# Phase 1 start-up: first-block value outputs staged in the rotary-table space, earlier row gathers, and leading high-by-high matmuls

A Trainium2 kernel in raw Bass, reviewed for correctness before it was run.

## The reference

~~~python
import numpy as np
import jax
import jax.numpy as jnp
def _softmax(x, axis=-1):
    return jax.nn.softmax(x, axis=axis)
def _gelu(x):
    return jax.nn.gelu(x, approximate=True)
def _silu(x):
    return jax.nn.silu(x)
def _sigmoid(x):
    return jax.nn.sigmoid(x)
def _layernorm(x, axis=-1, eps=1e-05):
    m = jnp.mean(x, axis=axis, keepdims=True)
    v = jnp.var(x, axis=axis, keepdims=True)
    return (x - m) / jnp.sqrt(v + eps)
def _scatter_add(tgt, idx, src, axis=0):
    return tgt.at[idx].add(src)
def _segment_sum(src, seg, n):
    return jax.ops.segment_sum(src, seg, n)
kernel_name = 'mk_decoder_preln_d1_seqx_r8_0a733c'
def setup_inputs(seed: int=0):
    np.random.seed(seed)
    _w = jnp.asarray
    def _rec_inputs():
        import jax
        import jax.numpy as jnp
        _rk = jax.random.key(seed)
        x = -0.0003929 + 0.9999 * jax.random.normal(jax.random.fold_in(_rk, 1), (32, 64, 512), jnp.float32)
        _lenS = 64 - jax.random.randint(jax.random.fold_in(_rk, 7), (32,), 0, max(1, 64 // 4) + 1, jnp.int32)
        _lenS2 = 64 - jax.random.randint(jax.random.fold_in(_rk, 8), (32,), 0, max(1, 64 // 4) + 1, jnp.int32)
        _ctx_4096P = jax.random.normal(jax.random.fold_in(_rk, 11), (32, 16, 512), jnp.float32)
        _ctx_4096c = jax.random.dirichlet(jax.random.fold_in(_rk, 511), 0.3 * jnp.ones((16,), jnp.float32), (32, 64))
        _ctx_4096t = jnp.einsum('bsk,bkd->bsd', _ctx_4096c, _ctx_4096P)
        _ctx_4096t = _ctx_4096t * jax.lax.rsqrt(jnp.mean(jnp.square(_ctx_4096t)) + 1e-12) * 0.953939
        ctx_4096 = 2.81802e-05 + 1.00001 * (_ctx_4096t + 0.3 * jax.random.normal(jax.random.fold_in(_rk, 611), (32, 64, 512), jnp.float32))
        pos_BxS2 = jnp.broadcast_to(jnp.arange(64, dtype=jnp.int32), (32, 64))
        _validS = jnp.arange(64)[None, :] < _lenS[:, None]
        _validS2 = jnp.arange(64)[None, :] < _lenS2[:, None]
        _causal = jnp.tril(jnp.ones((64, 64), dtype=bool))
        mask_BxSxS2_ik0 = jnp.where(jnp.broadcast_to(_validS2[:, None, :], (32, 64, 64)), 0, 1).astype(jnp.int32)
        return (x, ctx_4096, pos_BxS2, mask_BxSxS2_ik0)
    x, ctx_4096, pos_BxS2, mask_BxSxS2_ik0 = _rec_inputs()
    def _L0_attn_setup():
        import jax, jax.numpy as jnp
        import numpy as np
        HIDDEN = 512
        HEADS = 32
        D_K = HIDDEN // HEADS
        key = jax.random.key(seed)
        ks = jax.random.split(key, 5)
        scale = 1.0 / np.sqrt(HIDDEN)
        x = jax.random.normal(ks[0], (2, 256, HIDDEN), dtype=jnp.float32)
        w_q = jax.random.uniform(ks[1], (HIDDEN, HIDDEN), jnp.float32, -scale, scale)
        w_k = jax.random.uniform(ks[2], (HIDDEN, HIDDEN), jnp.float32, -scale, scale)
        w_v = jax.random.uniform(ks[3], (HIDDEN, HIDDEN), jnp.float32, -scale, scale)
        w_o = jax.random.uniform(ks[4], (HIDDEN, HIDDEN), jnp.float32, -scale, scale)
        return {'x': x, 'w_q': w_q, 'w_k': w_k, 'w_v': w_v, 'w_o': w_o}
    _L0_attn_all = _L0_attn_setup()
    _L0_attn_in = {k: v for k, v in _L0_attn_all.items() if k in ('w_q', 'w_k', 'w_v', 'w_o')}
    del _L0_attn_all
    def _L0_xattn_setup():
        import jax, jax.numpy as jnp
        import numpy as np
        B, S, E = (2, 256, 512)
        H, KVH, D = (32, 8, 128)
        GROUPS = H // KVH
        MAX_POS = 512
        ROPE_THETA = 10000.0
        def _rope_tables(max_pos, dim, theta):
            inv_freq = 1.0 / theta ** (jnp.arange(0, dim, 2, dtype=jnp.float32) / dim)
            t = jnp.arange(max_pos, dtype=jnp.float32)
            freqs = jnp.einsum('i,j->ij', t, inv_freq)
            emb = jnp.concatenate([freqs, freqs], axis=-1)
            return (jnp.cos(emb), jnp.sin(emb))
        def _rotate_half(x):
            x1, x2 = (x[..., :x.shape[-1] // 2], x[..., x.shape[-1] // 2:])
            return jnp.concatenate([-x2, x1], axis=-1)
        key = jax.random.key(seed)
        ks = jax.random.split(key, 8)
        scale_w = 1.0 / np.sqrt(E)
        query = jax.random.normal(ks[0], (B, S, E), dtype=jnp.float32)
        k_in = jax.random.normal(ks[1], (B, S, E), dtype=jnp.float32)
        v_in = jax.random.normal(ks[2], (B, S, E), dtype=jnp.float32)
        position_ids = jnp.broadcast_to(jnp.arange(S, dtype=jnp.int64), (B, S))
        src_mask = jnp.tril(jnp.ones((S, S), dtype=jnp.int32))
        src_mask = jnp.broadcast_to(src_mask, (B, S, S))
        Wq = jax.random.normal(ks[3], (E, H * D), dtype=jnp.float32) * scale_w
        Wk = jax.random.normal(ks[4], (E, KVH * D), dtype=jnp.float32) * scale_w
        Wv = jax.random.normal(ks[5], (E, KVH * D), dtype=jnp.float32) * scale_w
        Wo = jax.random.normal(ks[6], (H * D, E), dtype=jnp.float32) * scale_w
        return {'query': query, 'key': k_in, 'value': v_in, 'position_ids': position_ids, 'src_mask': src_mask, 'Wq': Wq, 'Wk': Wk, 'Wv': Wv, 'Wo': Wo}
    _L0_xattn_all = _L0_xattn_setup()
    _L0_xattn_in = {k: v for k, v in _L0_xattn_all.items() if k in ('Wq', 'Wk', 'Wv', 'Wo')}
    del _L0_xattn_all
    def _L0_ffn_setup():
        import jax, jax.numpy as jnp
        import numpy as np
        B, T, D_IN, D_OUT = (8, 256, 512, 512)
        N_LORAS, RANK = (16, 32)
        SCALING = 1.0
        key = jax.random.key(seed)
        ks = jax.random.split(key, 8)
        std = 1.0 / D_IN ** 0.5
        x = jax.random.normal(ks[0], (B, T, D_IN), dtype=jnp.float32)
        idx = jax.random.randint(ks[1], (B,), 0, N_LORAS)
        gate = jax.nn.one_hot(idx, N_LORAS, dtype=jnp.float32)
        kernel = jax.random.normal(ks[2], (D_IN, D_OUT), dtype=jnp.float32) * std
        bias = jnp.zeros((D_OUT,), dtype=jnp.float32)
        lora_A = jax.random.normal(ks[3], (N_LORAS, RANK, D_IN), dtype=jnp.float32) * std
        lora_B = jax.random.normal(ks[4], (N_LORAS, D_OUT, RANK), dtype=jnp.float32) * 0.01
        lora_A_shared = jax.random.normal(ks[5], (RANK, D_IN), dtype=jnp.float32) * std
        lora_B_shared = jax.random.normal(ks[6], (D_OUT, RANK), dtype=jnp.float32) * 0.01
        return {'x': x, 'gate': gate, 'kernel': kernel, 'bias': bias, 'lora_A': lora_A, 'lora_B': lora_B, 'lora_A_shared': lora_A_shared, 'lora_B_shared': lora_B_shared}
    _L0_ffn_all = _L0_ffn_setup()
    _L0_ffn_in = {k: v for k, v in _L0_ffn_all.items() if k in ('gate', 'kernel', 'bias', 'lora_A', 'lora_B', 'lora_A_shared', 'lora_B_shared')}
    del _L0_ffn_all
    return {'x': x, 'ctx_4096': ctx_4096, 'pos_BxS2': pos_BxS2, 'mask_BxSxS2_ik0': mask_BxSxS2_ik0, 'L0_attn_w_q': _L0_attn_in['w_q'], 'L0_attn_w_k': _L0_attn_in['w_k'], 'L0_attn_w_v': _L0_attn_in['w_v'], 'L0_attn_w_o': _L0_attn_in['w_o'], 'L0_xattn_Wq': _L0_xattn_in['Wq'], 'L0_xattn_Wk': _L0_xattn_in['Wk'], 'L0_xattn_Wv': _L0_xattn_in['Wv'], 'L0_xattn_Wo': _L0_xattn_in['Wo'], 'L0_ffn_gate': _L0_ffn_in['gate'], 'L0_ffn_kernel': _L0_ffn_in['kernel'], 'L0_ffn_bias': _L0_ffn_in['bias'], 'L0_ffn_lora_A': _L0_ffn_in['lora_A'], 'L0_ffn_lora_B': _L0_ffn_in['lora_B'], 'L0_ffn_lora_A_shared': _L0_ffn_in['lora_A_shared'], 'L0_ffn_lora_B_shared': _L0_ffn_in['lora_B_shared']}
def reference(x, ctx_4096, pos_BxS2, mask_BxSxS2_ik0, L0_attn_w_q, L0_attn_w_k, L0_attn_w_v, L0_attn_w_o, L0_xattn_Wq, L0_xattn_Wk, L0_xattn_Wv, L0_xattn_Wo, L0_ffn_gate, L0_ffn_kernel, L0_ffn_bias, L0_ffn_lora_A, L0_ffn_lora_B, L0_ffn_lora_A_shared, L0_ffn_lora_B_shared):
    import jax
    import jax.numpy as jnp
    def _L0_attn_ref(x, w_q, w_k, w_v, w_o):
        import jax, jax.numpy as jnp
        import numpy as np
        HIDDEN = 512
        HEADS = 32
        D_K = HIDDEN // HEADS
        B, S, _ = x.shape
        def proj(w):
            y = jnp.einsum('bsd,ed->bse', x, w)
            return y.reshape(B, S, HEADS, D_K).transpose(0, 2, 1, 3)
        q, k, v = (proj(w_q), proj(w_k), proj(w_v))
        scores = jnp.einsum('bhqd,bhkd->bhqk', q, k) / jnp.sqrt(jnp.float32(D_K))
        attn = jax.nn.softmax(scores, axis=-1)
        out = jnp.einsum('bhqk,bhkd->bhqd', attn, v)
        out = out.transpose(0, 2, 1, 3).reshape(B, S, HIDDEN)
        return jnp.einsum('bse,oe->bso', out, w_o)
    def _L0_xattn_ref(query, key, value, position_ids, src_mask, Wq, Wk, Wv, Wo):
        import jax, jax.numpy as jnp
        import numpy as np
        B, S, E = (2, 256, 512)
        H, KVH, D = (32, 8, 128)
        GROUPS = H // KVH
        MAX_POS = 512
        ROPE_THETA = 10000.0
        def _rope_tables(max_pos, dim, theta):
            inv_freq = 1.0 / theta ** (jnp.arange(0, dim, 2, dtype=jnp.float32) / dim)
            t = jnp.arange(max_pos, dtype=jnp.float32)
            freqs = jnp.einsum('i,j->ij', t, inv_freq)
            emb = jnp.concatenate([freqs, freqs], axis=-1)
            return (jnp.cos(emb), jnp.sin(emb))
        def _rotate_half(x):
            x1, x2 = (x[..., :x.shape[-1] // 2], x[..., x.shape[-1] // 2:])
            return jnp.concatenate([-x2, x1], axis=-1)
        nb, q_len, _ = query.shape
        q = (query @ Wq).reshape(nb, q_len, H, D).transpose(0, 2, 1, 3)
        k = (key @ Wk).reshape(nb, q_len, KVH, D).transpose(0, 2, 1, 3)
        v = (value @ Wv).reshape(nb, q_len, KVH, D).transpose(0, 2, 1, 3)
        cos_t, sin_t = _rope_tables(MAX_POS, D, ROPE_THETA)
        cos = cos_t[position_ids][:, None]
        sin = sin_t[position_ids][:, None]
        q = q * cos + _rotate_half(q) * sin
        k = k * cos + _rotate_half(k) * sin
        k = jnp.repeat(k, GROUPS, axis=1)
        v = jnp.repeat(v, GROUPS, axis=1)
        scores = jnp.einsum('bhqd,bhkd->bhqk', q, k) / jnp.sqrt(jnp.float32(D))
        mask = src_mask[:, None]
        scores = jnp.where(mask == 0, jnp.float32(-1000000000.0), scores)
        attn = jax.nn.softmax(scores, axis=-1)
        x = jnp.einsum('bhqk,bhkd->bhqd', attn, v)
        x = x.transpose(0, 2, 1, 3).reshape(nb, q_len, H * D)
        return x @ Wo
    def _L0_ffn_ref(x, gate, kernel, bias, lora_A, lora_B, lora_A_shared, lora_B_shared):
        import jax, jax.numpy as jnp
        import numpy as np
        B, T, D_IN, D_OUT = (8, 256, 512, 512)
        N_LORAS, RANK = (16, 32)
        SCALING = 1.0
        base_out = jnp.matmul(x, kernel) + bias
        b = gate.shape[0]
        x_flat = x.reshape(b, -1, x.shape[-1])
        A_eff = jnp.einsum('bn,nri->bri', gate, lora_A)
        B_eff = jnp.einsum('bn,nor->bor', gate, lora_B)
        Ax = jnp.einsum('bri,bti->btr', A_eff, x_flat)
        delta_flat = jnp.einsum('bor,btr->bto', B_eff, Ax)
        Ax_s = jnp.einsum('ri,bti->btr', lora_A_shared, x_flat)
        delta_flat = delta_flat + jnp.einsum('or,btr->bto', lora_B_shared, Ax_s)
        delta = delta_flat.reshape(x.shape[:-1] + (kernel.shape[-1],))
        return base_out + (SCALING * delta).astype(base_out.dtype)
    x = x + _L0_attn_ref(_layernorm(x, axis=-1), L0_attn_w_q, L0_attn_w_k, L0_attn_w_v, L0_attn_w_o)
    x = x + _L0_xattn_ref(_layernorm(x, axis=-1), ctx_4096, ctx_4096, pos_BxS2, mask_BxSxS2_ik0, L0_xattn_Wq, L0_xattn_Wk, L0_xattn_Wv, L0_xattn_Wo)
    x = x + _L0_ffn_ref(_layernorm(x, axis=-1), L0_ffn_gate, L0_ffn_kernel, L0_ffn_bias, L0_ffn_lora_A, L0_ffn_lora_B, L0_ffn_lora_A_shared, L0_ffn_lora_B_shared)
    return x
_drawn_inputs = setup_inputs
def setup_inputs(seed=0):
    import zlib
    import numpy as np
    out = dict(_drawn_inputs(seed))
    spreads = {'L0_ffn_bias': (0.0, 0.1)}
    factors = {'L0_attn_w_q': 5.87, 'L0_attn_w_k': 5.421}
    for name, (base, spread) in spreads.items():
        noise = np.random.default_rng([zlib.crc32(name.encode()), seed]).standard_normal(out[name].shape)
        drawn = base * np.exp(spread * noise) if base else spread * noise
        out[name] = jnp.asarray(drawn.astype(out[name].dtype))
    for name, factor in factors.items():
        out[name] = (out[name] * factor).astype(out[name].dtype)
    return out
~~~

## The kernel before

This version passed the check below.

Parts that the change does not touch are left out, as marked.

~~~python
import numpy as np
import concourse.bass as bass
from concourse import mybir
F32 = mybir.dt.float32
F32R = mybir.dt.float32r
I32 = mybir.dt.int32
ALU = mybir.AluOpType
ACT = mybir.ActivationFunctionType
AX = mybir.AxisListType
P = 128
BATCH, SEQ, HIDDEN = 32, 64, 512
TOKENS = BATCH * SEQ
TILES = TOKENS // P
BLOCK = 512
NB = TOKENS // BLOCK
TPB = BLOCK // P
KC = HIDDEN // P
EPS = 1e-5
H1, D1 = 32, 16
HPG1 = P // D1
G1 = H1 // HPG1
SETS = 2
H2, KVH, D2 = 32, 8, 128
HPG2 = H2 // KVH
HALF = D2 // 2
MAX_POS = 512
MASKED = -1e9 * float(np.sqrt(np.float32(D2)))
OPEN = 3.0e38
LB, NLORA, RANK = 8, 16, 32
NPC = P // RANK
NCH = NLORA // NPC
# ... lines 32 to 36 left out
def ds(start, size):
    return slice(start, start + size) if isinstance(start, int) else bass.ds(start, size)
def product3(nc, out, chunks, before=lambda c: None):
    last = len(chunks) - 1
    for c, (lh, ll, rh, rl) in enumerate(chunks):
        before(c)
        nc.tensor.matmul(out, lh, rh, start=(c == 0), stop=False)
        nc.tensor.matmul(out, lh, rl, start=False, stop=False)
        mm = nc.tensor.matmul(out, ll, rh, start=False, stop=(c == last))
    return mm
def walk(engine, groups, body):
# ... lines 48 to 57 left out
class Memory:
    def __init__(self, nc, stack, prefix):
        self.nc, self.stack, self.prefix = nc, stack, prefix
    def sb(self, name, shape, dt=F32):
        return self.stack.enter_context(self.nc.sbuf_tensor(self.prefix + name, shape, dt))
    def ps(self, name, shape=(P, 512)):
        return self.stack.enter_context(self.nc.psum_tensor(self.prefix + name, list(shape), F32))
    def sem(self, name):
        return self.stack.enter_context(self.nc.semaphore(self.prefix + name))
class Norm:
# ... lines 68 to 72 left out
    def collect(self, nc, t):
        nc.vector.bn_stats(self.stats[:, ds(t, 1), :].squeeze(1) if not isinstance(t, int) else self.stats[:, t, :],
                           self.x[:, ds(t, 1), :].squeeze(1) if not isinstance(t, int) else self.x[:, t, :]).then_inc(self.stat, 1)
    def before(self, part):
        return sum(len(p) + 1 for p in self.parts[:part])
# ... lines 78 to 97 left out
    def apply(self, nc, out, t):
        return nc.vector.tensor_scalar(out, self.x[:, ds(t, 1), :].squeeze(1) if not isinstance(t, int) else self.x[:, t, :],
                                       self.mv[:, ds(t, 1), 0], self.rstd[:, ds(t, 1)], ALU.subtract, ALU.mult)
def transpose_chunks(nc, out, src, ident):
# ... lines 102 to 104 left out
def rotate_terms(nc, ps, cos, sin, a, b):
    nc.vector.tensor_tensor(a[:, :], ps[:, :], cos, ALU.mult)
    nc.vector.tensor_tensor(b[0:HALF, :], ps[HALF:D2, :], sin[HALF:D2], ALU.mult)
    return nc.vector.tensor_tensor(b[HALF:D2, :], ps[0:HALF, :], sin[0:HALF], ALU.mult)
class KeysAndValues:
    def __init__(self, nc, m, base, banks, x, norm1, ident, drams, wv1_hi, wv1_lo):
        x_dram, ident_dram, pos_dram, table_dram, ctx_dram, wk_dram, wv_dram, wv1_dram, k_scr, v_scr, cos_scr, sin_scr = drams
        NKV = KVH * D2
        NH = NKV // BLOCK
        KB = 1024
        def sb(name, at, shape, dt=F32):
            return nc.alloc_sbuf_tensor_at("p1_" + name, shape, dt, offset=base + at)
        raw = {"k": sb("raw_k", 0, [P, KC, NKV]), "v": sb("raw_v", 16 * KB, [P, KC, NKV])}
        cos_t, sin_t = sb("cos_t", 32 * KB, [P, TOKENS]), sb("sin_t", 40 * KB, [P, TOKENS])
        rb = [sb("rb0", 48 * KB, [P, BLOCK]), sb("rb1", 144 * KB, [P, BLOCK])]
        k_out = [sb("k_out0", 50 * KB, [P, BLOCK]), sb("k_out1", 146 * KB, [P, BLOCK])]
        rows_of = [sb("rows0", 52 * KB, [P, 3 * TPB, 2 * D2]), sb("rows1", 170 * KB, [P, TPB, 2 * D2])]
        w_hi = {"v": sb("wv_hi", 64 * KB, [P, KC, NKV], F32R), "k": sb("wk_hi", 96 * KB, [P, KC, NKV], F32R)}
        w_lo = {"v": sb("wv_lo", 80 * KB, [P, KC, NKV], F32R), "k": sb("wk_lo", 112 * KB, [P, KC, NKV], F32R)}
        c_hi = [sb("c_hi0", 154 * KB, [P, KC, BLOCK], F32R), sb("c_hi1", 128 * KB, [P, KC, BLOCK], F32R)]
        c_lo = [sb("c_lo0", 162 * KB, [P, KC, BLOCK], F32R), sb("c_lo1", 136 * KB, [P, KC, BLOCK], F32R)]
        v_out = [sb(f"v_out{i}", (148 + 2 * i) * KB, [P, BLOCK]) for i in range(2)]
        pos = sb("pos", 152 * KB, [P, TILES], mybir.dt.uint32)
        c_raw = [raw["k"][:, :, 0:BLOCK]] + [raw["v"][:, :, 0:BLOCK]] * (NB - 1)
        wv1_raw = raw["k"][:, :, BLOCK:NKV]
        ps_r, ps_k, ps_v = banks
        def rows(t):
            return rows_of[t // (3 * TPB)][:, t % (3 * TPB), :]
        def values_bank(b, i):
            return ps_k[i % 2] if b == 0 and 2 <= i < TPB else ps_v[i % 2]
        pos_in, id_in, row_in, row_turned, row_copied, tables_out = (
            m.sem("p1_" + n) for n in ("pos_in", "id_in", "row_in", "row_turned", "row_copied", "tables_out"))
        x_in = [m.sem(f"p1_x_in{h}") for h in range(2)]
        k_raw_in = [m.sem(f"p1_k_raw_in{i}") for i in range(KVH // 2)]
        v_raw_in = [m.sem(f"p1_v_raw_in{i}") for i in range(NH * KC)]
        c_in0 = [m.sem(f"p1_c_in0_{c}") for c in range(KC)]
        c_in = m.sem("p1_c_in")
        part_hi, ready = {w: m.sem(f"p1_part_hi_{w}") for w in "kv"}, {w: m.sem(f"p1_ready_{w}") for w in "kv"}
        c_part, c_ready = m.sem("p1_c_part"), m.sem("p1_c_ready")
        k_done, v_done, k_terms, k_added, v_copied = (m.sem("p1_" + n) for n in ("k_done", "v_done", "k_terms", "k_added", "v_copied"))
        k_stored, v_stored = [m.sem(f"p1_k_stored{i}") for i in range(2)], [m.sem(f"p1_v_stored{i}") for i in range(2)]
        wv1_in, wv1_part, wv1_ready = (m.sem("p1_" + n) for n in ("wv1_in", "wv1_part", "wv1_ready"))
        self.k_stored, self.tables_out, self.v_done, self.c_ready = k_stored, tables_out, v_done, c_ready
        self.row_copied, self.wv1_ready = row_copied, wv1_ready
        def blocks(first, body):
            first()
            for b in range(1, NB):
                body(b)
        def sync(sp):
            for c in range(KC):
                sp.dma_start(c_raw[0][:, c, :], ctx_dram[:, c, 0:BLOCK]).then_inc(c_in0[c], 16)
                sp.dma_start(raw["v"][:, c, 0:BLOCK], wv_dram[:, c, 0:BLOCK]).then_inc(v_raw_in[c], 16)
            sp.dma_start(ident[:, :], ident_dram).then_inc(id_in, 16)
            for c in range(KC):
                sp.dma_start(raw["v"][:, c, BLOCK:NKV], wv_dram[:, c, BLOCK:NKV]).then_inc(v_raw_in[KC + c], 16)
            sp.wait_ge(c_ready, KC)
            for i in range(KVH):
                sp.dma_start(raw["k"][:, :, i * D2:(i + 1) * D2], wk_dram[:, :, i * D2:(i + 1) * D2]).then_inc(k_raw_in[i // 2], 16)
            def load_tokens(t):
                sp.dma_start(x[:, t, :], x_dram[:, t, :]).then_inc(x_in[t // KVH], 16)
            def store_tables(i):
                out, table = ((cos_scr, cos_t), (sin_scr, sin_t))[i % 2]
                cols = slice(i // 2 * BLOCK, (i // 2 + 1) * BLOCK)
                sp.dma_start(out[:, cols], table[:, cols]).then_inc(tables_out, 16)
            def store_keys(b, i):
                need(sp, k_added, b * KVH + i + 1)
                sp.dma_start(k_scr[i, ds(b, 1), :, :].rearrange("b p n -> p (b n)"), k_out[i % 2][:, :]).then_inc(k_stored[i % 2], 16)
            def store_values(b, i):
                need(sp, v_copied, b * KVH + i + 1)
                t, g0 = i % TPB, (i // TPB) * (KVH // NH)
                sp.dma_start(v_scr[g0:g0 + KVH // NH, ds(b, 1), :, t, :].rearrange("g b p d -> p (g b) d"),
                             v_out[i % 2][:, :].rearrange("p (g d) -> p g d", d=D2)).then_inc(v_stored[i % 2], 16)
            def first():
                for i in range(KVH):
                    store_values(0, i)
                load_context(1)
                sp.wait_ge(row_copied, 2)
                for i in range(KVH):
                    store_keys(0, i)
                    load_tokens(i)
            def load_context(b):
                need(sp, c_ready, b * KC)
                sp.wait_ge(ready["v"], NH * KC)
                sp.dma_start(c_raw[b], ctx_dram[:, :, ds(b * BLOCK, BLOCK)]).then_inc(c_in, 16)
            def body(b):
                if b + 1 < NB:
                    load_context(b + 1)
                if b == 1:
                    need(sp, ready["k"], KVH)
                    sp.dma_start(wv1_raw, wv1_dram).then_inc(wv1_in, 16)
                for i in range(KVH):
                    store_keys(b, i)
                    store_values(b, i)
                    if b == 1:
                        load_tokens(KVH + i)
                    if b == 2:
                        store_tables(i)
            blocks(first, body)
            sp.wait_ge(tables_out, 16 * 2 * NB)
            for i in range(2):
                sp.wait_ge(k_stored[i], 16 * NB * KVH // 2)
                sp.wait_ge(v_stored[i], 16 * NB * KVH // 2)
        def gpsimd(pool):
            pool.dma_start(pos[:, :], pos_dram).then_inc(pos_in, 16)
            pool.wait_ge(pos_in, 16)
            for n in range(NH * KC):
                pool.wait_ge(v_raw_in[n], 16)
            for t in range(TILES):
                pool.indirect_dma_start(rows(t), None, table_dram, bass.IndirectOffsetOnAxis(ap=pos[:, t:t + 1], axis=0)).then_inc(row_in, 16)
            def body(b):
                for i in range(KVH):
                    n = b * KVH + i
                    need(pool, k_terms, n + 1)
                    nc.gpsimd.tensor_tensor(k_out[i % 2][:, :], k_out[i % 2][:, :], rb[i % 2][:, :], ALU.add).then_inc(k_added, 1)
            blocks(lambda: body(0), body)
        def scalar(act, extra):
            def context_hi(b, c):
                nc.scalar.activation(c_hi[b % 2][:, c, :], c_raw[b][:, c, :], ACT.Copy).then_inc(c_part, 1)
            def value_weights_hi(n):
                h, c = n // KC, n % KC
                act.wait_ge(v_raw_in[n], 16)
                cols = slice(h * BLOCK, (h + 1) * BLOCK)
                nc.scalar.activation(w_hi["v"][:, c, cols], raw["v"][:, c, cols], ACT.Copy).then_inc(part_hi["v"], 1)
            def key_weights_hi(i):
                act.wait_ge(k_raw_in[i // 2], 32)
                cols = slice(i * D2, (i + 1) * D2)
                nc.scalar.activation(w_hi["k"][:, :, cols], raw["k"][:, :, cols], ACT.Copy).then_inc(part_hi["k"], 1)
            def own_value_weights_hi(c):
                need(act, wv1_in, 16)
                need(act, v_done, (NB - 1) * KVH)
                nc.scalar.activation(wv1_hi[:, c, :], wv1_raw[:, c, :], ACT.Copy).then_inc(wv1_part, 1)
            def copy_values(b, i):
                need(act, v_done, b * KVH + i + 1)
                need(act, v_stored[i % 2], (b * (KVH // 2) + i // 2) * 16)
                nc.scalar.activation(v_out[i % 2][:, :], values_bank(b, i)[:, :], ACT.Copy).then_inc(v_copied, 1)
            def first():
                for c in range(KC):
                    act.wait_ge(c_in0[c], 16)
                    context_hi(0, c)
                    value_weights_hi(c)
                for c in range(KC):
                    value_weights_hi(KC + c)
                for i in range(KVH):
                    copy_values(0, i)
                    key_weights_hi(i)
                for n in range(2 * NB):
                    act.wait_ge(row_turned, n + 1)
                    dst = (cos_t, sin_t)[n % 2]
                    nc.scalar.activation(dst[:, (n // 2) * BLOCK:(n // 2 + 1) * BLOCK], ps_r[n % 2][:, :], ACT.Copy).then_inc(row_copied, 1)
                act.wait_ge(c_in, 16)
                for c in range(KC):
                    context_hi(1, c)
            def body(b):
                for i in range(KVH):
                    if not (b == NB - 1 and i == KVH - 1):
                        copy_values(b, i)
                    if b + 1 < NB and i == 1:
                        need(act, c_in, (b + 1) * 16)
                        need(act, k_done, b * KVH)
                        need(act, v_done, b * KVH)
                    if b + 1 < NB and i % 2 == 1:
                        context_hi(b + 1, i // 2)
                    if b == NB - 1 and 1 <= i <= KC:
                        own_value_weights_hi(i - 1)
                    extra(b, i)
            blocks(first, body)
            copy_values(NB - 1, KVH - 1)
        def vector(dve, extra):
            def context_lo(b, c):
                need(dve, c_part, b * KC + c + 1)
                nc.vector.tensor_tensor(c_lo[b % 2][:, c, :], c_raw[b][:, c, :], c_hi[b % 2][:, c, :], ALU.subtract).then_inc(c_ready, 1)
            def value_weights_lo(n):
                h, c = n // KC, n % KC
                dve.wait_ge(part_hi["v"], n + 1)
                cols = slice(h * BLOCK, (h + 1) * BLOCK)
                nc.vector.tensor_tensor(w_lo["v"][:, c, cols], raw["v"][:, c, cols], w_hi["v"][:, c, cols], ALU.subtract).then_inc(ready["v"], 1)
            def key_weights_lo(i):
                dve.wait_ge(part_hi["k"], i + 1)
                cols = slice(i * D2, (i + 1) * D2)
                nc.vector.tensor_tensor(w_lo["k"][:, :, cols], raw["k"][:, :, cols], w_hi["k"][:, :, cols], ALU.subtract).then_inc(ready["k"], 1)
            def own_value_weights_lo(c):
                need(dve, wv1_part, c + 1)
                nc.vector.tensor_tensor(wv1_lo[:, c, :], wv1_raw[:, c, :], wv1_hi[:, c, :], ALU.subtract).then_inc(wv1_ready, 1)
            def rotate(b, i):
# ... lines 289 to 292 left out
                need(dve, k_stored[i % 2], (b * (KVH // 2) + i // 2) * 16)
                rotate_terms(nc, ps_k[i % 2], cos_t[:, ds(b * BLOCK, BLOCK)], sin_t[:, ds(b * BLOCK, BLOCK)], k_out[i % 2], rb[i % 2]).then_inc(k_terms, 1)
            def first():
                for c in range(KC):
# ... lines 297 to 306 left out
            def body(b):
                for i in range(KVH):
                    rotate(b, i)
                    if b + 1 < NB and i % 2 == 1:
                        context_lo(b + 1, i // 2)
                    if b < 3:
                        t = (b - 1) * KVH + i
                        if t % KVH == 0:
                            dve.wait_ge(x_in[t // KVH], 16 * KVH)
                        norm1.collect(nc, t)
                    if b == NB - 1 and 2 <= i <= KC + 1:
                        own_value_weights_lo(i - 2)
                    extra(b, i)
            blocks(first, body)
        def tensor(pe, extra):
            def keys(b, i, before=lambda c: None):
                need(pe, k_terms, b * KVH + i - 1)
                cols = slice(i * D2, (i + 1) * D2)
                product3(nc, ps_k[i % 2][:, :], [(w_hi["k"][:, c, cols], w_lo["k"][:, c, cols], c_hi[b % 2][:, c, :], c_lo[b % 2][:, c, :])
                                                 for c in range(KC)], before).then_inc(k_done, 1)
            def values(b, i):
                need(pe, v_copied, i - TPB + 1 if b == 0 and i < TPB + 2 else b * KVH + i - 1)
                t, h = i % TPB, i // TPB
                tile, cols = slice(t * P, (t + 1) * P), slice(h * BLOCK, (h + 1) * BLOCK)
                product3(nc, values_bank(b, i)[:, :], [(c_hi[b % 2][:, c, tile], c_lo[b % 2][:, c, tile], w_hi["v"][:, c, cols], w_lo["v"][:, c, cols])
                                                 for c in range(KC)]).then_inc(v_done, 1)
            def first_values():
                for c in range(KC):
                    pe.wait_ge(c_ready, c + 1)
                    pe.wait_ge(ready["v"], c + 1)
                    for i in range(TPB):
                        out, tile = values_bank(0, i)[:, :], slice(i * P, (i + 1) * P)
                        ch, cl, wh, wl = c_hi[0][:, c, tile], c_lo[0][:, c, tile], w_hi["v"][:, c, 0:BLOCK], w_lo["v"][:, c, 0:BLOCK]
                        nc.tensor.matmul(out, ch, wh, start=(c == 0), stop=False)
                        nc.tensor.matmul(out, ch, wl, start=False, stop=False)
                        mm = nc.tensor.matmul(out, cl, wh, start=False, stop=(c == KC - 1))
                        if c == KC - 1:
                            mm.then_inc(v_done, 1)
            def first():
                first_values()
                pe.wait_ge(ready["v"], NH * KC)
                for i in range(TPB, KVH):
                    values(0, i)
                need(pe, v_copied, TPB)
                for i in range(2):
                    pe.wait_ge(ready["k"], i + 1)
                    keys(0, i)
                pe.wait_ge(id_in, 16)
                pe.wait_ge(row_in, 16 * TILES)
                for n in range(2 * NB):
                    blk, part = n // 2, n % 2
                    need(pe, row_copied, n - 1)
                    for t in range(TPB):
                        tr = nc.tensor.transpose(ps_r[part][:, t * P:(t + 1) * P], rows(blk * TPB + t)[:, part * D2:(part + 1) * D2], ident[:, :])
                    tr.then_inc(row_turned, 1)
                for i in range(2, KVH):
                    pe.wait_ge(ready["k"], i + 1)
                    keys(0, i)
            def body(b):
                for i in range(KVH):
                    keys(b, i, (lambda c: need(pe, c_ready, b * KC + c + 1)) if i == 0 else (lambda c: None))
                    extra(b, i)
                    values(b, i)
            blocks(first, body)
        self.sync, self.gpsimd, self.scalar, self.vector, self.tensor = sync, gpsimd, scalar, vector, tensor
def attention(nc, stack_type, x, norm1, norm2, norm3, ident, wv_dram, wq_dram, wk_dram, wo_dram, heads_dram, first_drams, cross_drams,
              linear_drams):
    with stack_type() as stack:
        m = Memory(nc, stack, "p3_")
        SCALE = 1.0 / float(np.sqrt(np.float32(D1)))
        ITS = G1 * NB
        BB = BLOCK // SEQ
        ROWS, SPAN = 4, P // 4
        HALF_ROWS, HALVES = ROWS // 2, 2
        PARTS, PB = 4, BB // 2
        COLS = ROWS * BB
# ... lines 383 to 385 left out
        raw = {w: m.sb(f"raw_{w}", [P, KC, P]) for w in "qk"}
        w_hi = {w: m.sb(f"w{w}_hi", [P, KC, P], F32R) for w in "qk"}
        w_lo = {w: m.sb(f"w{w}_lo", [P, KC, P], F32R) for w in "qk"}
        wo_raw = m.sb("wo_raw", [P, HIDDEN])
# ... lines 390 to 411 left out
        xn_ready, transposed, tile_hi, tile_lo = (m.sem(n) for n in ("xn_ready", "transposed", "tile_hi", "tile_lo"))
        v_done, v_copied = m.sem("v_done"), m.sem("v_copied")
        raw_in = {w: m.sem(f"raw_in_{w}") for w in "qko"}
        part_hi = {w: m.sem(f"part_hi_{w}") for w in "qko"}
        ready = {w: m.sem(f"ready_{w}") for w in "qko"}
        heads_in, zeroed = m.sem("heads_in"), m.sem("zeroed")
# ... lines 418 to 430 left out
        def projection_bank(w, it):
            return ps_s[:, 2 * it + "qk".index(w), :] if it < 2 else ps_qk
        def group_of(it):
            return it // NB
# ... lines 435 to 453 left out
        def split_hi(act, w, g, after, count):
            need(act, raw_in[w], (g + 1) * 16)
            need(act, after, count)
            dst, src = (wo_hi[:, :], wo_raw[:, :]) if w == "o" else (w_hi[w][:, :, :], raw[w][:, :, :])
            nc.scalar.activation(dst, src, ACT.Copy).then_inc(part_hi[w], 1)
        def split_lo(dve, w, g):
            need(dve, part_hi[w], g + 1)
            if w == "o":
                sub = nc.vector.tensor_tensor(wo_lo[:, :], wo_raw[:, :], wo_hi[:, :], ALU.subtract)
            else:
                sub = nc.vector.tensor_tensor(w_lo[w][:, :, :], raw[w][:, :, :], w_hi[w][:, :, :], ALU.subtract)
            sub.then_inc(ready[w], 1)
        @block.tensor
        def _(pe):
            def project(w, it):
                need(pe, ready[w], group_of(it) + 1)
                need(pe, tile_lo, min((it + 1) * TPB, TILES))
                if it > 1 and w == "k":
                    need(pe, q_spread, it)
                    need(pe, v_copied, TILES)
                elif it > 1:
                    need(pe, pt_copied, (it - 2) * PARTS + 1)
                tokens = slice(block_of(it) * BLOCK, (block_of(it) + 1) * BLOCK)
                product3(nc, projection_bank(w, it)[:, :], [(w_hi[w][:, c, :], w_lo[w][:, c, :], xt_hi[:, c, tokens], xt_lo[:, c, tokens])
                                           for c in range(KC)]).then_inc(done[w], 1)
            def scores(it):
# ... lines 480 to 483 left out
                for b in range(BB):
                    for r in range(ROWS):
                        rows = slice(r * SPAN, (r + 1) * SPAN)
                        for e in range(SETS):
                            mm = nc.tensor.matmul(ps_s[e * SEQ:(e + 1) * SEQ, r, b * SEQ:(b + 1) * SEQ], q_x[it % 2][rows, b, e, :],
                                                  k_x[it % 2][rows, b * SEQ:(b + 1) * SEQ], start=True, stop=True)
                mm.then_inc(s_done, 1)
            def turn(it):
                for u in range(PARTS):
# ... lines 493 to 495 left out
                    elif u == 1:
                        need(pe, out_lo, it)
                    else:
                        need(pe, s_shifted, min((it + 1) * HALVES + 1, ITS * HALVES))
                    for i in range(PB):
# ... lines 501 to 503 left out
            def mix(it):
# ... lines 505 to 508 left out
                for b in range(BB):
                    for c in range(HPG1 // 2):
                        h, e = c // SETS, c % SETS
                        mm = nc.tensor.matmul(ps_o[c * 2 * D1:(c + 1) * 2 * D1, b * SEQ:(b + 1) * SEQ], v_x[it % 2][:, b, c, :],
                                              pt[:, h * BB + b, e * SEQ:(e + 1) * SEQ], start=True, stop=True)
                mm.then_inc(pv_done, 1)
            def output(it, t):
# ... lines 516 to 596 left out
        def _(act):
# ... lines 598 to 604 left out
            def copy_k(it):
                need(act, done["k"], it + 1)
                need(act, s_done, it - 1)
                nc.scalar.activation(k_x[it % 2][:, :], projection_bank("k", it)[:, :], ACT.Copy).then_inc(k_spread, 1)
            def exponentials(it, h):
                need(act, s_shifted, it * HALVES + h + 1)
# ... lines 611 to 614 left out
            def copy_turned(it, u):
                need(act, p_turned, it * PARTS + u + 1)
                need(act, pv_done, it)
                nc.scalar.activation(pt[:, u * PB:(u + 1) * PB, :].rearrange("p i q -> p (i q)"), ps_p[u][:, :], ACT.Copy).then_inc(pt_copied, 1)
            def move_values(it):
                need(act, pv_done, it - 1)
# ... lines 621 to 626 left out
            def outputs_hi(it):
                need(act, pv_done, it + 1)
                need(act, transposed, TILES)
                need(act, y_done, it * TPB)
                nc.scalar.activation(o_hi[:, :], ps_o[:, :], ACT.Copy).then_inc(out_hi, 1)
            def tile_parts_hi(t):
                need(act, transposed, t + 1)
                need(act, kv.wv1_ready, KC)
                nc.scalar.activation(xt_hi[:, :, t * P:(t + 1) * P], ps_t[t % 2].rearrange("p (c n) -> p c n", c=KC), ACT.Copy).then_inc(tile_hi, 1)
            def copy_values(t):
                need(act, v_done, t + 1)
                nc.scalar.activation(v1[:, t, :], ps_v[t % 2][:, :], ACT.Copy).then_inc(v_copied, 1)
            def beside_values(b, i):
                if b == NB - 1 and i == 0:
# ... lines 641 to 870 left out
class CrossAttention:
    def __init__(self, nc, m, base, banks, prior, x, norm2, norm3, ident, drams, linear_drams):
        mask_dram, cos_scr, sin_scr, wq_dram, wo_dram, k_scr, v_scr = drams
        SCALE = 1.0 / float(np.sqrt(np.float32(D2)))
        ITS, H = KVH * NB, HPG2
        PRIOR_ITS = G1 * NB
        PAIR, HALVES = 2, 2
        UT = TPB // HALVES
        UB = UT * P // SEQ
        SETS = PAIR * UB
        COLS = HALVES * SETS
        KB = 1024
# ... lines 883 to 927 left out
        LAST = ITS - 1
# ... lines 929 to 932 left out
        def sync(sp):
            def load_q(g, h):
# ... lines 935 to 937 left out
                sp.dma_start(raw[h][:, :].rearrange("p (c d) -> p c d", c=KC),
                             wq_dram[:, :, (g * H + h) * D2:(g * H + h + 1) * D2]).then_inc(raw_in[h], 16)
            def load_o(g, h):
                need(sp, ready["q"], 4 * g + h + 1)
                sp.dma_start(raw[h][:, :], wo_dram[(g * H + h) * D2:(g * H + h + 1) * D2, :]).then_inc(raw_in[h], 16)
            need(sp, prior["q_done"], PRIOR_ITS)
            need(sp, prior["k_done"], PRIOR_ITS)
# ... lines 945 to 947 left out
            need(sp, prior["v_moved"], PRIOR_ITS)
            sp.dma_start(cos_t[:, :], cos_scr).then_inc(tables_in, 16)
            sp.dma_start(sin_t[:, :], sin_scr).then_inc(tables_in, 16)
            need(sp, prior["s_done"], PRIOR_ITS)
            for r in range(2):
# ... lines 953 to 963 left out
        def split_q_hi(act, g, h):
            need(act, raw_in[h], (loads_of_raw("q", g) + 1) * 16)
            need(act, q_done, (g * NB - 1) * H + h + 1)
            if g == 0 and h == 0:
                need(act, prior["v_placed"], PRIOR_ITS)
                need(act, prior["v_moved"], PRIOR_ITS)
            nc.scalar.activation(w_hi["q"][h][:, :], raw[h][:, :], ACT.Copy).then_inc(part_hi["q"], 1)
        def split_q_lo(pool, g, h):
            need(pool, part_hi["q"], 4 * g + h + 1)
            nc.gpsimd.tensor_tensor(w_lo["q"][h][:, :], raw[h][:, :], w_hi["q"][h][:, :], ALU.subtract).then_inc(ready["q"], 1)
        def split_o_hi(act, g, h):
            need(act, raw_in[h], (loads_of_raw("o", g) + 1) * 16)
            need(act, y_done, g * NB * TPB)
            if g == 0 and h == 0:
                need(act, prior["p_turned"], PRIOR_ITS * 4)
            nc.scalar.activation(w_hi["o"][h][:, :], raw[h][:, :], ACT.Copy).then_inc(part_hi["o"], 1)
        def split_o_lo(pool, g, h):
            need(pool, part_hi["o"], 4 * g + h + 1)
            nc.gpsimd.tensor_tensor(w_lo["o"][h][:, :], raw[h][:, :], w_hi["o"][h][:, :], ALU.subtract).then_inc(ready["o"], 1)
        def tensor(pe):
            def queries(it, h):
# ... lines 985 to 1127 left out
        def scalar(act):
# ... lines 1129 to 1139 left out
            def values_hi(it):
                need(act, v_loaded, (it + 1) * 16)
                need(act, pv_done, it * 2)
                nc.scalar.activation(v_hi[:, :], v_in[:, :], ACT.Copy).then_inc(v_part, 1)
            def exponentials(it):
                need(act, s_shifted, it + 1)
                nc.scalar.activation(s[:, :, :], s[:, :, :], ACT.Exp, scale=SCALE).then_inc(p_exp, 1)
            def turned_hi(it, half):
                need(act, p_turned, 2 * it + half + 1)
                need(act, pv_done, 2 * (it - 1) + half + 1)
                nc.scalar.activation(pt_hi[:, half * UT:(half + 1) * UT, :].rearrange("p t q -> p (t q)"), ps_p[half][:, :], ACT.Copy).then_inc(pt_part, 1)
            def outputs_hi(it, half):
                need(act, pv_done, 2 * it + half + 1)
                need(act, y_done, (it - 1) * TPB + (half + 1) * UT)
                for r in range(2):
                    nc.scalar.activation(o_hi[:, half * UT:(half + 1) * UT, :, r, :],
                                         ps_o[2 * half + r][:, :].rearrange("p (t h q) -> p t h q", t=UT, h=H), ACT.Copy).then_inc(out_hi, 1)
            def normalise_tile(t):
                need(act, folded, t // TPB + 1)
# ... lines 1159 to 1162 left out
            def tile_parts_hi(t):
                need(act, transposed, t + 1)
                if t == 0:
                    need(act, prior["q_done"], PRIOR_ITS)
                    need(act, prior["k_done"], PRIOR_ITS)
                nc.scalar.activation(xt_hi[:, :, t * P:(t + 1) * P], tile_bank(t).rearrange("p (c n) -> p c n", c=KC), ACT.Copy).then_inc(all_hi, 1)
            def first_loads():
                need(act, prior["s_done"], PRIOR_ITS)
# ... lines 1171 to 1240 left out
        def vector(dve):
# ... lines 1242 to 1263 left out
            def rotate(it, h):
# ... lines 1265 to 1273 left out
                if k == 2:
                    need(dve, prior["pv_done"], PRIOR_ITS)
                rotate_terms(nc, ps_q[h], cos_t[:, tokens(it)], sin_t[:, tokens(it)], q_rot[:, h, :], rb).then_inc(q_terms, 1)
            def turned_lo(it, half):
                need(dve, pt_part, 2 * it + half + 1)
# ... lines 1279 to 1439 left out
class LoraLinear:
    BYTES = 96 * 1024
# ... lines 1442 to 1516 left out
    def copy_a(self, act):
        for c in range(KC):
            act.wait_ge(self.a_done, c + 1)
            self.nc.scalar.activation(self.a_all[:, c, :], self.ps_a[c % 2][:, 0:LB * RANK], ACT.Copy).then_inc(self.a_copied, 1)
    def weights_hi(self, act):
        act.wait_ge(self.loads["w"], 32)
        self.nc.scalar.activation(self.w_hi[:, :, :], self.w_raw[:, :, :], ACT.Copy).then_inc(self.w_part, 1)
    def shared_parts_hi(self, act):
        act.wait_ge(self.zeroed, 6)
        act.wait_ge(self.loads["shared"], 32)
        self.nc.scalar.activation(self.a_hi[:, :, RANK:2 * RANK], self.as_raw[:, :, :], ACT.Copy).then_inc(self.shared_hi, 1)
        for q in range(2):
            self.nc.scalar.activation(self.b_hi[q][RANK:2 * RANK, :], self.bs_raw[RANK:2 * RANK, :], ACT.Copy).then_inc(self.shared_hi, 1)
    def copy_b_front(self, act):
        act.wait_ge(self.bm_done, 1)
        for b in range(NPC):
            self.nc.scalar.activation(self.b_raw[:, b, :], self.ps_b[0][b * RANK:(b + 1) * RANK, :], ACT.Copy).then_inc(self.b_front, 1)
    def tile_parts_hi(self, act, n):
        q = n % 2
        for t in self.tiles(n):
# ... lines 1537 to 1539 left out
            self.nc.scalar.activation(self.t_hi[q][:, :, u * P:(u + 1) * P], self.ps_t[u][:, :].rearrange("p (c n) -> p c n", c=KC),
                                      ACT.Copy).then_inc(self.tile_hi, 1)
        need(act, self.r_done, n)
        need(act, self.a_copied, KC)
        self.nc.scalar.activation(self.a_hi[:, :, 0:RANK], self.a_all[:, :, n * RANK:(n + 1) * RANK], ACT.Copy).then_inc(self.ag_hi, 1)
        need(act, self.y_done, (n - 1) * self.GT)
        need(act, self.b_front, NPC)
        need(act, self.b_back, LB - NPC)
        self.nc.scalar.activation(self.b_hi[q][0:RANK, :], self.b_raw[:, n, :], ACT.Copy).then_inc(self.bg_hi, 1)
    def rank_parts_hi(self, act, n):
        need(act, self.r_done, n + 1)
        need(act, self.y_done, n * self.GT)
        self.nc.scalar.activation(self.r_hi[:, :], self.ps_r[:, 0:self.GTOK], ACT.Copy).then_inc(self.rank_hi, 1)
    def zero_a(self, dve):
        self.dead(dve)
# ... lines 1555 to 1561 left out
    def weights_lo(self, dve):
        dve.wait_ge(self.w_part, 1)
        self.nc.vector.tensor_tensor(self.w_lo[:, :, :], self.w_raw[:, :, :], self.w_hi[:, :, :], ALU.subtract).then_inc(self.w_ready, 1)
    def shared_parts_lo(self, dve):
        dve.wait_ge(self.zeroed, 6)
# ... lines 1567 to 1633 left out
    def linear(self, pe, n):
        q = n % 2
        need(pe, self.w_ready, 1)
        for t in self.tiles(n):
# ... lines 1638 to 1648 left out
            self.nc.tensor.matmul(self.ps_y[u][:, :], self.r_hi[:, tile], bl, start=False, stop=False)
            self.nc.tensor.matmul(self.ps_y[u][:, :], self.r_lo[:, tile], bh, start=False, stop=True).then_inc(self.y_done, 1)
def decoder_layer(nc, stack_type, x, ctx, pos, mask, wq1, wk1, wv1, wo1, wq2, wk2, wv2, wo2, gate, wf, bias, la, lb, las, lbs,
                  ident_c, heads_c, eye_c, table_c, out):
    by_chunk = "(c p) n -> p c n"
    by_tile = "(t p) n -> p t n"
    with stack_type() as stack:
        m = Memory(nc, stack, "")
        k_scr = nc.dram_tensor("k_scratch", (KVH, NB, P, BLOCK), F32, kind="Internal").ap()
        v_scr = nc.dram_tensor("v_scratch", (KVH, NB, P, TPB, D2), F32, kind="Internal").ap()
        cos_scr = nc.dram_tensor("cos_scratch", (P, TOKENS), F32, kind="Internal").ap()
        sin_scr = nc.dram_tensor("sin_scratch", (P, TOKENS), F32, kind="Internal").ap()
# ... lines 1661 to 1682 left out
def kernel(**inputs):
# ... lines 1684 to 1687 left out
    arrays = {
# ... lines 1689 to 1700 left out
        "heads_c": np.repeat(np.tile(np.eye(SETS, dtype=np.float32), (HPG1 // SETS, 1)), D1, axis=0),
        "eye_c": np.tile(np.eye(RANK, dtype=np.float32), (NPC, 1)),
# ... lines 1703 to 1706 left out
    for name, value in arrays.items():
# ... lines 1708 to 1712 left out
        args.append(nc.dram_tensor("in_" + name, value.shape, dt, kind="ExternalInput").ap())
    args.append(nc.dram_tensor("out", (TOKENS, HIDDEN), F32, kind="ExternalOutput").ap())
# ... lines 1715 to 1718 left out
~~~

## The change

The change shortens the start of the keys-and-values phase. The eight value outputs of block 0 each get a slot of their own in the still empty `cos_t`/`sin_t` space, so the copies out of PSUM no longer wait for stores to free the two `v_out` buffers. The table copies later take a slot over once its store has finished. The row gathers start after half of the value weights have arrived, and TensorE begins the first high-by-high products before the low parts are ready.

~~~diff
--- before.py
+++ after.py
@@ -129,8 +129,10 @@
         wv1_raw = raw["k"][:, :, BLOCK:NKV]
         ps_r, ps_k, ps_v = banks
         def rows(t):
             return rows_of[t // (3 * TPB)][:, t % (3 * TPB), :]
+        def values_out(b, i):
+            return (cos_t, sin_t)[i % 2][:, i // 2 * BLOCK:(i // 2 + 1) * BLOCK] if b == 0 else v_out[i % 2][:, :]
         def values_bank(b, i):
             return ps_k[i % 2] if b == 0 and 2 <= i < TPB else ps_v[i % 2]
         pos_in, id_in, row_in, row_turned, row_copied, tables_out = (
             m.sem("p1_" + n) for n in ("pos_in", "id_in", "row_in", "row_turned", "row_copied", "tables_out"))
@@ -172,9 +174,9 @@
             def store_values(b, i):
                 need(sp, v_copied, b * KVH + i + 1)
                 t, g0 = i % TPB, (i // TPB) * (KVH // NH)
                 sp.dma_start(v_scr[g0:g0 + KVH // NH, ds(b, 1), :, t, :].rearrange("g b p d -> p (g b) d"),
-                             v_out[i % 2][:, :].rearrange("p (g d) -> p g d", d=D2)).then_inc(v_stored[i % 2], 16)
+                             values_out(b, i).rearrange("p (g d) -> p g d", d=D2)).then_inc(v_stored[i % 2], 16)
             def first():
                 for i in range(KVH):
                     store_values(0, i)
                 load_context(1)
@@ -206,9 +208,9 @@
                 sp.wait_ge(v_stored[i], 16 * NB * KVH // 2)
         def gpsimd(pool):
             pool.dma_start(pos[:, :], pos_dram).then_inc(pos_in, 16)
             pool.wait_ge(pos_in, 16)
-            for n in range(NH * KC):
+            for n in range(KC):
                 pool.wait_ge(v_raw_in[n], 16)
             for t in range(TILES):
                 pool.indirect_dma_start(rows(t), None, table_dram, bass.IndirectOffsetOnAxis(ap=pos[:, t:t + 1], axis=0)).then_inc(row_in, 16)
             def body(b):
@@ -234,10 +236,11 @@
                 need(act, v_done, (NB - 1) * KVH)
                 nc.scalar.activation(wv1_hi[:, c, :], wv1_raw[:, c, :], ACT.Copy).then_inc(wv1_part, 1)
             def copy_values(b, i):
                 need(act, v_done, b * KVH + i + 1)
-                need(act, v_stored[i % 2], (b * (KVH // 2) + i // 2) * 16)
-                nc.scalar.activation(v_out[i % 2][:, :], values_bank(b, i)[:, :], ACT.Copy).then_inc(v_copied, 1)
+                if b > 0:
+                    need(act, v_stored[i % 2], (b * (KVH // 2) + i // 2) * 16)
+                nc.scalar.activation(values_out(b, i), values_bank(b, i)[:, :], ACT.Copy).then_inc(v_copied, 1)
             def first():
                 for c in range(KC):
                     act.wait_ge(c_in0[c], 16)
                     context_hi(0, c)
@@ -248,8 +251,9 @@
                     copy_values(0, i)
                     key_weights_hi(i)
                 for n in range(2 * NB):
                     act.wait_ge(row_turned, n + 1)
+                    act.wait_ge(v_stored[n % 2], 16 * (n // 2 + 1))
                     dst = (cos_t, sin_t)[n % 2]
                     nc.scalar.activation(dst[:, (n // 2) * BLOCK:(n // 2 + 1) * BLOCK], ps_r[n % 2][:, :], ACT.Copy).then_inc(row_copied, 1)
                 act.wait_ge(c_in, 16)
                 for c in range(KC):
@@ -330,15 +334,20 @@
                 tile, cols = slice(t * P, (t + 1) * P), slice(h * BLOCK, (h + 1) * BLOCK)
                 product3(nc, values_bank(b, i)[:, :], [(c_hi[b % 2][:, c, tile], c_lo[b % 2][:, c, tile], w_hi["v"][:, c, cols], w_lo["v"][:, c, cols])
                                                  for c in range(KC)]).then_inc(v_done, 1)
             def first_values():
+                pe.wait_ge(c_part, 1)
+                pe.wait_ge(part_hi["v"], 1)
+                for i in range(TPB):
+                    nc.tensor.matmul(values_bank(0, i)[:, :], c_hi[0][:, 0, i * P:(i + 1) * P], w_hi["v"][:, 0, 0:BLOCK], start=True, stop=False)
                 for c in range(KC):
                     pe.wait_ge(c_ready, c + 1)
                     pe.wait_ge(ready["v"], c + 1)
                     for i in range(TPB):
                         out, tile = values_bank(0, i)[:, :], slice(i * P, (i + 1) * P)
                         ch, cl, wh, wl = c_hi[0][:, c, tile], c_lo[0][:, c, tile], w_hi["v"][:, c, 0:BLOCK], w_lo["v"][:, c, 0:BLOCK]
-                        nc.tensor.matmul(out, ch, wh, start=(c == 0), stop=False)
+                        if c > 0:
+                            nc.tensor.matmul(out, ch, wh, start=False, stop=False)
                         nc.tensor.matmul(out, ch, wl, start=False, stop=False)
                         mm = nc.tensor.matmul(out, cl, wh, start=False, stop=(c == KC - 1))
                         if c == KC - 1:
                             mm.then_inc(v_done, 1)
~~~

## The check

The check is the build for the chip, then a run in the instruction-level simulator with its race detector on. The run must end, and the outputs must be finite and agree with the reference within bounds. The ways it can end:

A. it passes
B. a data race: two accesses to the same memory (SBUF, PSUM or DRAM) that nothing orders, a PSUM bank conflict among them
C. a semaphore race: a wait that different increments can meet, or an increment or clear that is not ordered with a wait and can change what the wait sees
D. deadlock or hang: instructions wait on each other for ever, whether the build finds the cycle, the simulator stops, or the run times out
E. NaN or inf turns up in an output or on the way
F. wrong values: finite, but they differ from the reference by more than the check allows
G. a read of memory that was never written or still holds another tile's data, or an access out of bounds
H. the build refuses the kernel: no space, an operand or instruction that the hardware rules do not allow, or a check of the builder such as low-precision accumulation
I. the chip stops the program with an error

## The review, before the run

**Leading matmuls in `first_values`.** They read `c_hi[0][:, 0, :]` and `w_hi["v"][:, 0, 0:BLOCK]`. `pe.wait_ge(c_part, 1)` and `pe.wait_ge(part_hi["v"], 1)` cover both, and each is a count of ScalarE increments in program order. The four outputs lie in four banks: `ps_v[0]`, `ps_v[1]`, `ps_k[0]`, `ps_k[1]`. Each bank gets exactly one `start=True`, and for c = 0 the second high-by-high matmul is skipped. Only the issue order changes. Safe.

**PSUM reuse.** `values(0, 4)` and `values(0, 5)` wait for `v_copied` 1 and 2, and i = 6, 7 wait for 5 and 6. `keys(0, 0)` waits for `v_copied` 4 before it overwrites `ps_k`. Safe.

**Gathers after `KC` loads.** `rows0` occupies 52–64 KB and `rows1` 170–174 KB. Raw value weights are at 16–32 KB, their split parts at 64–96 KB, and `c_lo0` ends at 170 KB. The dropped waits protected no gather destination. TensorE still waits for `16 * TILES`, the full count. Safe.

**Slots.** Each table is 2048 fp32 per partition, that is four slots of 512. Value i uses table i % 2 at column block i // 2, so the eight slots are disjoint. Table copy n takes the slot of value n. Shapes agree with `v_out`.

**Progress.** ScalarE issues all eight copies before its first new wait. SP issues all eight stores before it waits for `row_copied`. There is no cycle.

**Block 1 and later.** `copy_values(1, i)` for i = 0, 1 waits for 64, which is everything block 0 puts on that semaphore. Later copies again have one store outstanding per semaphore. Safe.

**Least trusted: `act.wait_ge(v_stored[n % 2], 16 * (n // 2 + 1))`.** This line must prove that store n has finished reading its slot before ScalarE writes the table there.

Before the change, `copy_values(0, i)` waited for `v_stored[i % 2]` at `(i // 2) * 16`. Store 2 could therefore not be issued until store 0 was complete, so one DMA per semaphore was in flight. The new `if b > 0:` removes that wait for block 0.

SP's `store_values(0, i)` waits only for `v_copied`. Stores 0, 2, 4 and 6 can all be in flight on `v_stored[0]`, and 1, 3, 5 and 7 on `v_stored[1]`. The total on each is 64, but ScalarE waits for 16, 32, 48 and 64.

At n = 0 a value of 16 can be four engine completions from each of four stores, or all of store 2 while store 0 still reads. Only the wait for 64 is unambiguous. The Trainium skill's "DMA: Bandwidth & Descriptors" says that a DMA's engines finish independently, that issue order on one queue does not order completions, and that each in-flight slot needs its own semaphore.

Nothing else closes the gap. The first two `row_turned` increments depend on gathers, the identity load, keys and `v_copied`, never on `v_stored`. The activation may therefore overwrite `cos_t[:, 0:512]` while store 0 is still reading it. The same holds for n = 1 to 5.

The rest of the visible code avoids this pattern. `v_raw_in` has eight semaphores, `c_in0` four, `x_in` two and `k_raw_in` four. The shared `tables_out` and `row_in` are waited on only at their full total.

A race detector should object to the intermediate wait itself, since different increments can meet it. It might instead name the slot overwrite as a data race. If it models one queue's DMAs as completing in order, the kernel passes. With one semaphore per block-0 store, or a wait for 64 before the first table copy, the ordering would hold.

**Numerics.** The same products are summed in the same order in each bank; only the issue order between banks changes. No concern.

Chances: A 13%, B 12%, C 70%, D 1%, E 0.5%, F 1.5%, G 1%, H 0.5%, I 0.5%.

Forecast: C

## The result

The version failed with a semaphore race.

~~~text
SemaphoreRace: Activation (I-12040) waits for semaphore $179 p3_p1_v_stored0 >= 16, which can be met by SP (I-167) (incremented it to 16) and also by SP (I-179) (incremented it to 64): on hardware the wait may pass after either.
~~~

## Why

**What the tool names.** The waiter is ScalarE and the wait is `v_stored0 >= 16`. After the change, ScalarE has one wait with that value on that semaphore: trip n = 0 of `act.wait_ge(v_stored[n % 2], 16 * (n // 2 + 1))`. Trip n = 1 waits for 16 on `v_stored[1]`. `copy_values` no longer waits in block 0, and its first wait in block 1 is for 64.

**Who increments.** `store_values(0, i)` puts i = 0, 2, 4, 6 on `v_stored[0]`, 16 each, so the simulated values are 16, 32, 48 and 64. I-167 took the semaphore to 16, which is store 0. I-179 took it to 64, which is store 6. The numbers differ by 12, which fits six stores of one wait and one DMA each.

**Why four stores are in flight.** Before the change, `copy_values(0, i)` waited for `(i // 2) * 16`. Copy 2 came after store 0 had completed, and store 2 needs `v_copied` 3, so the stores on one semaphore went out one at a time. The new `if b > 0:` drops that wait in block 0. This is right for the copies, since each now has a slot of its own. The same wait had also kept the increments in order. SP now issues all eight stores behind `need(sp, v_copied, b * KVH + i + 1)` alone, and no store waits for another.

**How the message follows.** With four unordered stores on one semaphore, 16 need not be store 0. The tool finds that store 6 could meet the wait as well as store 0. Nothing else orders store 0 before the first table copy, because the first `row_turned` increment does not depend on `v_stored`. The waits for 16, 32 and 48 are ambiguous on both semaphores, six in all (n = 0 to 5). The waits for 64 at n = 6 and 7 are not, because 64 is everything block 0 adds. The message names the first.

**Lines without a part in it.** The leading matmuls in `first_values`, the shorter wait loop in `gpsimd` and the disjoint slots of `values_out` do not touch these increments.

**Smallest repair, not run.** Write the new wait as `act.wait_ge(v_stored[n % 2], 16 * (KVH // 2))`. It asks for 64, which only all four stores together can reach. Block 1 cannot add to it early: `store_values(1, 0)` needs `v_copied` 9, and ScalarE makes that copy after the table copies. SP issues all eight stores before it waits for `row_copied`, so no new cycle appears. This cures the ordering rather than silencing the check. Its price is that the first table copy waits for all four stores on its semaphore. Eight semaphores, one per block-0 store, would keep the finer waits, if the kernel had that many to spare. That too was not run, and the waits that count `v_stored` later would have to change.

**Not settled.** The run does not show whether a slot was ever overwritten too early, nor whether anything else in this version would fail after the repair.

## On a chip

It could do harm on a chip: the Trainium skill's "DMA: Bandwidth & Descriptors" says a DMA's engines finish independently and that early completions of a later DMA on a shared semaphore can fill the count of an earlier one. ScalarE could then write a cosine table block into a slot that slower engines have not finished reading, and `v_scr` would receive table values. How often the timing would allow this is not shown; the first table copy comes after two key products and the first four transposes, so the stores may usually be done.

## The review in hindsight

The forecast was right in letter and place. The deciding step was to ask what the removed wait had also done: "Store 2 could therefore not be issued until store 0 was complete, so one DMA per semaphore was in flight." From there the count of four stores at 16 each against waits for 16, 32, 48 and 64 gave the race.

One example in that passage goes too far: "or all of store 2 while store 0 still reads". The stores go out on one queue and have the same shape, so they should use the same engines. The DMA page says that on one engine's queue a later descriptor's completion guarantees that an earlier one has finished reading. All sixteen completions of store 2 would thus imply that store 0 had been read. The real hazard is the mixed count, with fast engines counted for several stores while slow ones are still at store 0, which the review also gave.

## What to carry to other kernels

When a change gives each in-flight transfer a buffer of its own and drops a reuse wait, check whether that wait also kept one DMA at a time on a shared semaphore. If several DMAs can then be in flight on it, a wait for an intermediate count no longer names one of them. Check that each such wait asks for the full cumulative count of every increment that can have been issued by then, or that the transfer it guards has a semaphore of its own, or that every increment beyond its count is issued only behind a wait for the counted ones.
